# A change to a kernel

A Trainium2 kernel in raw Bass. Each change is traced through the code before it is run; then its result is given, and at the end why.

## The inputs

From the reference program:

~~~python
kernel_name = 'mk_hybrid_d1_jaxref_r8_6f90a3'
~~~

The reference program's inputs, by name, type and shape:

~~~text
L0_attn_a_x: float32 [4, 1024, 128]
L0_attn_a_w_attn: float32 [256, 128]
L0_attn_a_b_attn: float32 [256]
L0_attn_a_w_k2: float32 [128, 128]
L0_attn_a_b_k2: float32 [128]
L0_attn_a_w_proj: float32 [128, 128]
L0_attn_a_b_proj: float32 [128]
L0_attn_b_W_in: float32 [128, 512]
L0_attn_b_conv_w: float32 [256, 1, 4]
L0_attn_b_conv_b: float32 [256]
L0_attn_b_W_x: float32 [256, 96]
L0_attn_b_W_dt: float32 [64, 256]
L0_attn_b_b_dt: float32 [256]
L0_attn_b_A_log: float32 [256, 16]
L0_attn_b_D: float32 [256]
L0_attn_b_W_out: float32 [256, 128]
L0_ffn_sw1: float32 [128, 256]
L0_ffn_sw2: float32 [128, 256]
L0_ffn_sw3: float32 [256, 128]
L0_ffn_ew1: float32 [8, 128, 256]
L0_ffn_ew2: float32 [8, 128, 256]
L0_ffn_ew3: float32 [8, 256, 128]
L0_ffn_rw: float32 [128, 8]
L0_ffn_rb: float32 [8]
~~~

## The kernel

This version passes the check below. Parts that the changes do not touch are left out, as marked.

~~~python
from contextlib import ExitStack
import concourse.bass as bass
from concourse import mybir
ALU = mybir.AluOpType
ACT = mybir.ActivationFunctionType
AX = mybir.AxisListType
F32 = mybir.dt.float32
BF16 = mybir.dt.bfloat16
I32 = mybir.dt.int32
P = 128
B, T, D = 4, 1024, 128
N = B * T
HEADS, HD = 16, 8
GH = 4
GPB = HEADS // GH
GROUPS = B * GPB
BLK = T // P
PARTS = 3
COMBOS = PARTS * PARTS
KROWS = COMBOS * HD
# ... lines 21 to 24 left out
UNIT = 512
UPT = UNIT // P
ds = bass.ds
class Mem:
    def __init__(self, nc, ctx, stage):
        self.nc, self.ctx, self.stage, self.sems = nc, ctx, stage, []
    def sb(self, name, shape, dt=F32):
        return self.ctx.enter_context(self.nc.sbuf_tensor(f"{self.stage}_{name}", shape, dt))
    def ps(self, name, shape, dt=F32):
        return self.ctx.enter_context(self.nc.psum_tensor(f"{self.stage}_{name}", shape, dt))
    def sem(self, name):
        self.sems.append(self.ctx.enter_context(self.nc.semaphore(f"{self.stage}_{name}")))
        return self.sems[-1]
# ... lines 38 to 43 left out
    def pair(self, name):
        return [self.sem(f"{name}{k}") for k in range(2)]
class Turns:
    def __init__(self, eng, name, strides, room=4, first=0):
        self.eng = eng
        self.kept = {s: eng.alloc_register(f"{name}_turn_x{s}") for s in strides}
        self.scratch = [eng.alloc_register(f"{name}_value{n}") for n in range(room)]
        self.held = {}
        for s, r in self.kept.items():
            eng.reg_mov(r, s * first)
    def step(self):
        self.held = {}
        for s, r in self.kept.items():
            self.eng.reg_add(r, r, s)
    def at(self, stride, c):
        if c == 0:
            return self.kept[stride]
        if (stride, c) in self.held:
            return self.held[stride, c]
        if len(self.held) == len(self.scratch):
            r = self.held.pop(next(iter(self.held)))
        else:
            r = self.scratch[len(self.held)]
        self.held[stride, c] = r
        self.eng.reg_add(r, self.kept[stride], c)
        return r
class Linear:
    def __init__(self, turns, i, a=1, b=0):
        self.turns, self.i, self.a, self.b = turns, i, a, b
    def __mul__(self, n):
        return Linear(self.turns, self.i, self.a * n, self.b * n)
    def __add__(self, n):
        return Linear(self.turns, self.i, self.a, self.b + n)
    def __sub__(self, n):
        return self + -n
def now(v):
    return v.turns.at(v.a, v.b) if isinstance(v, Linear) else v
def constants(nc, m, dram):
    c = {}
    c["ident"] = m.sb("ident", [P, P])
# ... lines 84 to 86 left out
    c["strict"] = m.sb("strict", [P, GH, P])
    c["same_head"] = m.sb("same_head", [P, P])
    zrow = m.sb("zrow", [1, D])
    filled, made, zero_stored = m.sem("filled"), m.sem("made"), m.sem("zero_stored")
    with nc.Block() as block:
        @block.gpsimd
        def _(pool):
# ... lines 94 to 108 left out
            for d in range(HD):
                nc.gpsimd.affine_select(out=heads, in_=heads, compare_op=ALU.not_equal, fill=1.0, base=-GH * d,
                                        pattern=[[-GH * HD, GPB], [-1, GH], [0, HD]], channel_multiplier=1).then_inc(made, 1)
                pool.wait_ge(made, 6 + d)
        @block.sync
        def _(sp):
            sp.wait_ge(filled, 7)
            sp.dma_start(dram["xn"][N:N + 1, :], zrow[:]).then_inc(zero_stored, 16)
            sp.wait_ge(zero_stored, 16)
    return c
def project(nc, dram, c, a):
    with ExitStack() as ctx:
        m = Mem(nc, ctx, "proj")
        wrow = m.sb("wrow", [P, 3, P])
        wT = m.sb("wT", [P, 3, P])
        brow = m.sb("brow", [1, 3, P])
# ... lines 125 to 127 left out
        x = [m.sb(f"x{k}", [P, UPT, D]) for k in range(2)]
        stats = m.sb("stats", [P, UPT, 6])
        mv = [m.sb(f"mv{k}", [P, UPT, 2]) for k in range(2)]
        veps = m.sb("veps", [P, UPT])
        power = m.sb("power", [P, UPT])
        rstd = [m.sb(f"rstd{k}", [P, UPT]) for k in range(2)]
        xn = [m.sb(f"xn{k}", [P, UPT, D]) for k in range(2)]
# ... lines 135 to 142 stand in the diff
        w_loaded, w_turned, w_ready = m.sem("w_loaded"), m.sem("w_turned"), m.sem("w_ready")
        bias_ready, ones_ready = m.sem("bias_ready"), m.sem("ones_ready")
        veps_ready, passed = m.pair("veps"), m.sem("passed")
        x_loaded, stat, mean, rstd_ready, xn_ready = (m.pair(n) for n in ("x_loaded", "stat", "mean", "rstd", "xn_ready"))
        vp_ready, xT_made, xT_ready, mm_done = (m.pair(n) for n in ("vp_ready", "xT_made", "xT_ready", "mm_done"))
        q_ready, k_ready, ka_ready, qa_ready = (m.pair(n) for n in ("q_ready", "k_ready", "ka_ready", "qa_ready"))
        part1, rest1, part2, part3 = (m.pair(n) for n in ("part1", "rest1", "part2", "part3"))
        xn_stored, vp_stored, f_stored, parts_stored = (m.pair(n) for n in ("xn_st", "vp_st", "f_st", "parts_st"))
        def unit_of(t, i, k):
            at = ds(i * T + k * UNIT, UNIT) if not isinstance(i, int) else slice(i * T + k * UNIT, i * T + (k + 1) * UNIT)
# ... lines 153 to 155 left out
        with nc.Block() as block:
            @block.sync
            def _(sp):
                sp.dma_start(wrow[:, 0:2, :], a["w_attn"].rearrange("(j p) d -> p j d", p=P)).then_inc(w_loaded, 16)
                sp.dma_start(wrow[:, 2, :], a["w_k2"]).then_inc(w_loaded, 16)
                sp.dma_start(brow[:, 0:2, :], a["b_attn"].rearrange("(o j p) -> o j p", o=1, p=P)).then_inc(w_loaded, 16)
                sp.dma_start(brow[:, 2, :], a["b_k2"].rearrange("(o p) -> o p", o=1)).then_inc(w_loaded, 16)
                for k in range(2):
                    sp.dma_start(x[k][:], a["x"][k * UNIT:(k + 1) * UNIT, :].rearrange("(j p) d -> p j d", p=P)).then_inc(x_loaded[k], 16)
                def stores(i, k, more):
                    sp.wait_ge(xn_ready[k], i * UPT + UPT)
                    sp.dma_start(unit_of(dram["xn"], i, k), xn[k][:]).then_inc(xn_stored[k], 16)
                    if more:
                        sp.dma_start(x[k][:], unit_of(a["x"], i + 1, k)).then_inc(x_loaded[k], 16)
                    sp.wait_ge(vp_ready[k], i + 1)
                    sp.dma_start(unit_of(dram["vp"], i, k), vp[k][:].rearrange("p j h d -> p j (h d)")).then_inc(vp_stored[k], 16)
                def store_parts(i, k):
                    for s in range(PARTS):
                        sp.wait_ge((part1, part2, part3)[s][k], i + 1)
# ... lines 175 to 190 left out
            def _(dve):
                dve.wait_ge(w_loaded, 64)
                for j in range(3):
                    nc.vector.tensor_copy(bperm[:, j, :].rearrange("p (g d h) -> p g d h", g=GPB, h=GH),
                                          brow[:, j, :].rearrange("p (g h d) -> p g d h", g=GPB, h=GH)).then_inc(w_ready, 1)
                dve.wait_ge(w_turned, 1)
                nc.vector.tensor_copy(bias[:], psw[:, 3 * P:3 * P + 3]).then_inc(w_ready, 1)
                for j in range(3):
                    nc.vector.tensor_copy(wT[:, j, :].rearrange("p (g d h) -> p g d h", g=GPB, h=GH),
                                          psw[:, j * P:(j + 1) * P].rearrange("p (g h d) -> p g d h", g=GPB, h=GH)).then_inc(w_ready, 1)
                dve.wait_ge(w_ready, 7)
                nc.vector.tensor_scalar(sbias[:, 1:2], bias[:, 1:2], 1.0, None, ALU.mult).then_inc(bias_ready, 1)
                nc.vector.tensor_scalar(sbias[:, 0:1], bias[:, 0:1], SCALE, None, ALU.mult).then_inc(bias_ready, 1)
                nc.vector.tensor_scalar(sbias[:, 2:3], bias[:, 2:3], SCALE * 0.02, None, ALU.mult).then_inc(bias_ready, 1)
                def means(i, k):
                    dve.wait_ge(x_loaded[k], i * 16 + 16)
# ... lines 207 to 213 left out
                    dve.sem_inc(passed, 1)
                    for j in range(UPT):
                        nc.vector.bn_aggr(mv[k][:, j, :], stats[:, j, :]).then_inc(mean[k], 1)
                def normalise(i, k):
                    dve.wait_ge(rstd_ready[k], i + 1)
                    dve.wait_ge(xT_made[k], i)
                    dve.wait_ge(vp_ready[k], i)
                    dve.wait_ge(xn_stored[k], i * 16)
                    for j in range(UPT):
                        nc.vector.tensor_scalar(xn[k][:, j, :], x[k][:, j, :], mv[k][:, j, 0:1], rstd[k][:, j:j + 1],
                                                ALU.subtract, ALU.mult).then_inc(xn_ready[k], 1)
                def split_first(i, k):
# ... lines 226 to 239 stand in the diff
                with dve.Fori(0, B - 1) as i:
                    for k in range(2):
                        normalise(*ahead(i, k))
                        means(i + 1, k)
                        split_first(i, k)
                normalise(B - 1, 1)
                for k in range(2):
                    split_first(B - 1, k)
            @block.tensor
            def _(pe):
                pe.wait_ge(w_loaded, 64)
                for j in range(3):
                    turned = nc.tensor.transpose(psw[:, j * P:(j + 1) * P], wrow[:, j, :], c["ident"][:])
                pe.wait_ge(w_ready, 3)
                for j in range(3):
                    turned = nc.tensor.matmul(psw[:, 3 * P + j:3 * P + j + 1],
                                              bperm[:, j, :],
                                              c["ident"][0:1, 0:1], start=True, stop=True)
                turned.then_inc(w_turned, 1)
                pe.wait_ge(w_ready, 7)
                with pe.Fori(0, B) as i:
                    for k in range(2):
                        pe.wait_ge(xn_ready[k], i * UPT + UPT)
                        pe.wait_ge(xT_ready[k], i)
                        for j in range(UPT):
                            turned = nc.tensor.transpose(psx[k][:, j * P:(j + 1) * P], xn[k][:, j, :], c["ident"][:])
# ... lines 266 to 269 left out
                        pe.wait_ge(ka_ready[1 - k], i + k)
# ... lines 271 to 342 left out
STACKS = 4
RING = 4
SROWS = KROWS + PARTS
def rows_of(u):
    ch, j = UNITS[u]
    at = max(j * P, ch * QW)
# ... lines 349 to 360 left out
    for half in range(2):
# ... lines 362 to 368 left out
ROWT = row_tiles()
# ... lines 370 to 375 left out
def slot_costs():
# ... lines 377 to 380 left out
    for s, (u, heads) in enumerate(STEPS):
        half = len(heads) // 2 * rows_of(u)[1]
# ... lines 383 to 387 left out
    total, at, out = sum(cost[q] for q in slots), 0, {}
    for q in slots:
        at += cost[q]
        done = sum(len(v) for v in out.values())
# ... lines 392 to 412 left out
RPP = len(ORDER)
# ... lines 414 to 425 left out
def nth(g, x):
    if not isinstance(g, int):
        return g * RPP + (FIRST - 1 + x + 1)
    before = sum(kept(p, q) for p in range(g) for q in range(RPP))
# ... lines 430 to 435 left out
def attention(nc, dram, c):
    with ExitStack() as ctx:
        m = Mem(nc, ctx, "attn")
        qs = [m.sb(f"qs{k}", [SROWS, GH, T], BF16) for k in range(STACKS)]
        ks = [m.sb(f"ks{k}", [SROWS, GH, T], BF16) for k in range(STACKS)]
# ... lines 441 to 455 left out
        filled, passed, ones_ready, ones_stored = (m.sem(n) for n in ("filled", "passed", "ones_ready", "ones_st"))
        q_loaded, k_loaded = ([m.sem(f"{n}{k}") for k in range(STACKS)] for n in ("q_ld", "k_ld"))
        v_loaded, v_wide = m.pair("v_ld"), m.sem("v_wide")
# ... lines 459 to 464 left out
        split = [dram["parts"][q * PARTS:(q + 1) * PARTS].rearrange("s b (g d h) t -> (b g) s d (h t)", g=GPB, h=GH) for q in range(2)]
        yar = dram["yar"].rearrange("g (c j p) n -> g c p j n", c=2, p=P)
        def load_stack(sp, g, k):
            for s in range(PARTS):
                at = s * PARTS * HD
                sp.dma_start(ks[k][at:at + PARTS * HD], split[1][g]).then_inc(k_loaded[k], 16)
                sp.dma_start(qs[k][at:at + PARTS * HD],
                             split[0][g, s].unsqueeze(0).broadcast_to([PARTS, HD, GH * T])).then_inc(q_loaded[k], 16)
# ... lines 473 to 479 left out
        def row_tile(k, n, loads, bank, free):
# ... lines 481 to 485 left out
            blk, half, heads, w = ROWT[n]
# ... lines 487 to 507 left out
                done = nc.tensor.transpose(ps_rows[bank][:, b * P:(b + 1) * P], o[ch][:, b * P:(b + 1) * P], c["ident"][:])
# ... lines 509 to 540 left out
        def max_tile(g, n, bank, nth_done):
# ... lines 542 to 544 left out
            blk, half, heads, w = ROWT[n]
# ... lines 546 to 634 left out
        def widen(pool, g, k, loads):
            pool.wait_ge(v_loaded[k % 2], now(loads * 16))
            if not isinstance(g, int) or g >= 2:
                pool.wait_ge(pv_done, now((g - 1) * UPG))
            pool.sem_inc(passed, 1)
            nc.gpsimd.tensor_copy(vw[k % 2][:, :, :, 0:HD + 1].rearrange("p j h n -> p (j h) n"),
                                  vc[k % 2][:].rearrange("p j (h n) -> p (j h) n", h=GH)).then_inc(v_wide, 1)
# ... lines 642 to 664 left out
        with nc.Block() as block:
# ... lines 666 to 731 left out
            def _(act):
                act_group(act, 0, 0, False)
                turns = Turns(act, "attn_act", ATTN_STRIDES)
                with act.Fori(0, rounds) as turn:
                    i = Linear(turns, turn)
                    for k in range(4):
                        act_group(act, i * 4 + (k + 1), (k + 1) % 4, True)
                    turns.step()
# ... lines 740 to 743 left out
            def _(pool):
                for k in range(2):
                    nc.gpsimd.memset(vw[k][:], 0.0).then_inc(filled, 1)
                pool.wait_ge(filled, 2)
                widen(pool, 0, 0, 1)
                pool_group(pool, 0, 0, True, 1)
                turns = Turns(pool, "attn_pool", ATTN_STRIDES)
                with pool.Fori(0, rounds) as turn:
                    i = Linear(turns, turn)
                    for k in range(4):
                        pool_group(pool, i * 4 + (k + 1), (k + 1) % 4, True, i * 2 + ((k + 2) // 2 + 1))
                    turns.step()
                for g in range(GROUPS - 3, GROUPS):
# ... lines 757 to 964 stand in the diff
TILES_IN = N // P
SUB = 2
ROWS = SUB * P
TILES_EX = TOP * N // ROWS + EXPERTS
REGION = N + ROWS
EW = 2 * HIDDEN + HC * D
IDLE = EXPERTS * REGION
FULL = TOP * N // ROWS
ROWS_EX = IDLE + (TILES_EX - FULL) * ROWS
PADS = EXPERTS + TILES_EX - FULL
XROW = D + 2
TOKEN, GATE = D, D + 1
PADROW = TOP * N
# ... lines 978 to 981 left out
def unit_no(i, k):
    return slice(i * 2 + k, i * 2 + k + 1) if isinstance(i, int) else ds(i * 2 + k, 1)
def past(s, n):
    return not isinstance(s, int) or s >= n
def ffn(nc, dram, c, a, stage, src, dst):
    with ExitStack() as ctx:
# ... lines 988 to 993 left out
        w_loaded = m.sem("w_ld")
# ... lines 995 to 999 left out
def route(nc, dram, c, a, stage, src, w, w_loaded, count, t):
    with ExitStack() as ctx:
# ... lines 1002 to 1004 left out
        ones, before = m.sb("ones", [P, P], BF16), m.sb("before", [P, P], BF16)
# ... lines 1006 to 1009 left out
        xn = [m.sb(f"xn{k}", [P, TOP, UPT, XROW]) for k in range(2)]
# ... lines 1011 to 1031 left out
        s_loaded, ready, passed, counted = m.sem("s_ld"), m.sem("ready"), m.sem("passed"), m.sem("counted")
        x_loaded, xr_loaded, xT_made, stored = m.pair("x_ld"), m.pair("xr_ld"), m.sem("xT_made"), m.pair("stored")
# ... lines 1034 to 1124 left out
                done = nc.tensor.transpose(ps_x[:, j * P:(j + 1) * P], xn[k][:, 0, j, 0:D], c["ident"][:])
# ... lines 1126 to 1217 left out
                nc.vector.tensor_copy(before[:], c["strict"][:, 0, :]).then_inc(ready, 1)
# ... lines 1219 to 1337 left out
def make_table(nc, dve, t, count, step_dve, tabled):
    tiles, tilesi, ends, starts, onesv = t["tiles"], t["tilesi"], t["ends"], t["starts"], t["onesv"]
    tile, enum, begun, over, mine, rows, idle = (t[n] for n in ("tile", "enum", "begun", "over", "mine", "rows", "idle"))
    eid, first, at_expert, firsti = t["eid"], t["first"], t["at_expert"], t["firsti"]
# ... lines 1342 to 1367 left out
def run_experts(nc, dram, c, stage, w, w_loaded, t, base, base_loaded):
    with ExitStack() as ctx:
# ... lines 1370 to 1380 left out
        step, passed = m.sem("step"), m.sem("passed")
# ... lines 1382 to 1465 left out
                            done = nc.tensor.transpose(ps_x[q % 2][:, j * P:(j + 1) * P], x[q][:, j, 0:D], c["ident"][:])
# ... lines 1467 to 1513 left out
        both = [m.sb(f"both{k}", [P, UNIT]) for k in range(2)]
        out = [m.sb(f"out{u}", [P, UNIT]) for u in range(units)]
        y_loaded = [m.sem(f"y_ld{u}") for u in range(units)]
        both_ready, out_ready, stored = m.sem("both"), m.sem("out"), m.sem("stored")
# ... lines 1518 to 1544 left out
def routing_scratch(nc, m, dram, stages):
    for name, shape, dt in (("ex", (ROWS_EX, XROW), F32), ("ey", (PADROW + PADS * ROWS, D), F32), ("base", (N, D), F32)):
        dram[name] = nc.dram_tensor(f"{name}_dram", shape, dt).ap()
# ... lines 1548 to 1551 left out
CH = INNER // P
# ... lines 1553 to 1559 left out
def scan(nc, dram, c, a, kept, dst):
    with ExitStack() as ctx:
        m = Mem(nc, ctx, "ssm")
        win, wconv = m.sb("win", [P, 2 * INNER]), m.sb("wconv", [P, TAPS, INNER])
        half = [m.sb(f"half{n}", [P, UPT, D]) for n in range(TOP)]
# ... lines 1565 to 1573 left out
        xn, xr = m.sb("xn", [P, UPT, D]), m.sb("xr", [P, UPT, D])
# ... lines 1575 to 1593 left out
        ps_y = [m.ps(f"ps_y{ch}", [P, UNIT]) for ch in range(CH)]
        w_loaded, w_ready, filled, passed, passed_sp, a_ready = (m.sem(n) for n in ("w_ld", "w_ready", "filled", "passed", "passed_sp", "a_ready"))
        x_loaded, stat, mean, veps_ready, rstd_ready, xn_ready = (m.pair(n) for n in ("x_ld", "stat", "mean", "veps", "rstd", "xn"))
# ... lines 1597 to 1602 left out
        dbx_done, scan_done, hc_done, y_done = (m.pair(n) for n in ("dbx", "scan", "hc", "y_done"))
# ... lines 1604 to 1615 left out
                done = nc.tensor.transpose(ps_m[:, j * P:(j + 1) * P], xn[:, j, :], c["ident"][:])
# ... lines 1617 to 1762 left out
                nc.tensor.matmul(ps_y[ch][:], c["ident"][:], hc[ch][r % 2][:], start=r == 0, stop=r == STATES - 1).then_inc(y_done[k], 1)
# ... lines 1764 to 1778 left out
        def core_dve(dve, i, k, n):
# ... lines 1780 to 1789 left out
            for ch in range(CH):
# ... lines 1791 to 1793 left out
                if k == 0:
                    state, start = h0[ch][:, n, :], 0.0
                else:
# ... lines 1797 to 1800 left out
                    state, start = h1[ch][:, n % 2, :], h0[ch][:, n, UNIT - 1:UNIT]
                nc.vector.tensor_tensor_scan(state, decay[ch][n % 2][:], ps_d[ch][:], start, ALU.mult, ALU.add).then_inc(scan_done[k], 1)
        def core_pool(pool, i, k, n):
            pool.wait_ge(c_kept[k], now(i * STATES + n + 1))
            for ch in range(CH):
# ... lines 1806 to 1810 left out
                state = h0[ch][:, n, :] if k == 0 else h1[ch][:, n % 2, :]
# ... lines 1812 to 1832 left out
        def add_x(dve, i, k):
            dve.wait_ge(o_done[k], now(i + 1))
            dve.wait_ge(xr_loaded[k], now(i * 16 + 16))
            dve.wait_ge(out_stored[1 - k], now((i + k) * 16))
            nc.vector.tensor_tensor(out[:].rearrange("p j d -> p (j d)"), ps_m[:], xr[:].rearrange("p j d -> p (j d)"), ALU.add).then_inc(out_ready[k], 1)
# ... lines 1838 to 1876 left out
        with nc.Block() as block:
# ... lines 1878 to 1978 left out
            def _(pool):
                nc.gpsimd.memset(power[:], -0.5).then_inc(filled, 1)
                nc.gpsimd.memset(pick[:], 0.0).then_inc(filled, 1)
                sum_pool(pool, 0, 0)
                pool.wait_ge(filled, 3)
                prepare_pool(pool, 0, 0, 1)
                for s in range(PARTS):
                    nc.gpsimd.affine_select(out=pick[:], in_=pick[:], compare_op=ALU.not_equal, fill=1.0, base=-BC * s,
                                            pattern=[[-1, BC], [0, P]], channel_multiplier=1).then_inc(filled, 1)
                    pool.wait_ge(filled, 4 + s)
                pool.sem_inc(filled, 1)
                pool_unit(pool, 0, 0, True)
                turns = Turns(pool, "ssm_pool", SCAN_STRIDES)
                with pool.Fori(0, last) as turn:
                    i = Linear(turns, turn)
                    pool_unit(pool, i, 1, True)
                    pool_unit(pool, i + 1, 0, True)
                    turns.step()
                pool_unit(pool, last, 1, False)
        m.clear()
def build(nc, x, w_attn, b_attn, w_k2, b_k2, w_proj, b_proj, W_in, conv_w, conv_b, W_x, W_dt, b_dt, A_log, D_skip, W_out,
          sw1, sw2, sw3, ew1, ew2, ew3, rw, rb, y):
    rows = x.rearrange("b t d -> (b t) d")
# ... lines 2002 to 2008 stand in the diff
    with ExitStack() as ctx:
        m = Mem(nc, ctx, "const")
        c = constants(nc, m, dram)
        routing_scratch(nc, m, dram, ("ffn1", "ffn2"))
        project(nc, dram, c, {"x": rows, "w_attn": w_attn, "b_attn": b_attn, "w_k2": w_k2, "b_k2": b_k2})
        attention(nc, dram, c)
        memory(nc, dram, c, {"x": rows, "w_proj": w_proj, "b_proj": b_proj})
        ffn(nc, dram, c, experts, "ffn1", dram["x1"], None)
        scan(nc, dram, c, {"W_in": W_in, "conv_w": conv_w, "conv_b": conv_b, "W_x": W_x, "W_dt": W_dt, "b_dt": b_dt,
                           "A_log": A_log, "D": D_skip, "W_out": W_out}, x2, x3)
# ... lines 2019 to 2041 left out
~~~

## The check

Each version is built for the chip and then run in the instruction-level simulator with its race detector on. The run must end, and the outputs must be finite and agree with the reference within bounds. A version can fail by a data race, a semaphore race, a deadlock, NaN or inf, wrong values, a read of memory that it has not written, or a refusal by the build. The simulator fills memory that was never written with NaN and refuses most reads of bytes that still belong to an earlier tile.

## Change 1, to the kernel above

~~~diff
--- before.py
+++ after.py
@@ -135,8 +135,8 @@
         vp = [m.sb(f"vp{k}", [P, UPT, HEADS, HD + 1]) for k in range(2)]
         xnT = [m.sb(f"xnT{k}", [P, UNIT]) for k in range(2)]
         f = [m.sb(f"f{k}", [P, 4, UNIT]) for k in range(2)]
-        r = [m.sb(f"r{k}", [P, 4, UNIT]) for k in range(2)]
-        parts = [m.sb(f"parts{k}", [P, 4, PARTS, UNIT], BF16) for k in range(2)]
+        r = [m.sb(f"r{k}", [P, 2, UNIT]) for k in range(2)]
+        parts = [m.sb(f"parts{k}", [P, 2, PARTS, UNIT], BF16) for k in range(2)]
         psw = m.ps("psw", [P, UNIT])
         psx = [m.ps(f"psx{k}", [P, UNIT]) for k in range(2)]
         psq = [m.ps(f"psq{j}", [P, UNIT]) for j in range(3)]
@@ -226,14 +226,12 @@
                     dve.wait_ge(q_ready[k], i + 1)
                     nc.vector.scalar_tensor_tensor(f[k][:, 2, :], f[k][:, 0, :], 0.02, f[k][:, 0, :],
                                                    ALU.mult, ALU.min).then_inc(qa_ready[k], 1)
-                    dve.wait_ge(qa_ready[k], i + 1)
                     dve.wait_ge(k_ready[k], i + 1)
-                    dve.wait_ge(ka_ready[k], i + 1)
                     dve.wait_ge(parts_stored[k], i * 16)
-                    nc.vector.tensor_copy(parts[k][:, :, 0, :], f[k][:]).then_inc(part1[k], 1)
+                    nc.vector.tensor_copy(parts[k][:, :, 0, :], f[k][:, 0:2, :]).then_inc(part1[k], 1)
                     dve.wait_ge(part1[k], i + 1)
                     dve.wait_ge(part3[k], i)
-                    nc.vector.tensor_tensor(r[k][:], f[k][:], parts[k][:, :, 0, :], ALU.subtract).then_inc(rest1[k], 1)
+                    nc.vector.tensor_tensor(r[k][:], f[k][:, 0:2, :], parts[k][:, :, 0, :], ALU.subtract).then_inc(rest1[k], 1)
                 for k in range(2):
                     means(0, k)
                 normalise(0, 0)
@@ -757,208 +755,243 @@
                     pool_group(pool, g, g % 4, g + 1 < GROUPS, (g + 1) // 2 + 1)
         m.clear()
 HALF = BLK // 2
-MEM_STRIDES = sorted({1, 2, 7, 8, 16, 32, 64, 2 * PARTS * 16, 2 * PARTS * 16})
+RTILES = 4
+AM_RING = 2
+BLOCKS = B * BLK
+HALVES = B * 2
 def memory(nc, dram, c, a):
     with ExitStack() as ctx:
         m = Mem(nc, ctx, "mem")
-        wrow, wT, wpad = m.sb("wrow", [P, P]), m.sb("wT", [P, P]), m.sb("wpad", [P, GPB, P])
+        wrow, wT = m.sb("wrow", [P, P]), m.sb("wT", [P, P])
         brow, bias2 = m.sb("brow", [P, P]), m.sb("bias2", [P, P])
-        qs = [m.sb(f"qs{k}", [KROWS, GH, T], BF16) for k in range(2)]
-        ks = [m.sb(f"ks{k}", [KROWS, GH, T], BF16) for k in range(2)]
-        yt, vs, e = m.sb("yt", [P, BLK, D]), m.sb("vs", [P, BLK, D]), m.sb("e", [P, BLK, D])
-        kaT, qaT, ka = m.sb("kaT", [P, T]), m.sb("qaT", [P, T]), m.sb("ka", [P, BLK, P])
-        yT = m.sb("yT", [P, T])
-        x, xb, x1 = m.sb("x", [P, BLK, D]), m.sb("xb", [P, BLK, D]), m.sb("x1", [P, BLK, D])
-        state = m.sb("state", [P, BLK, HEADS, 32])
-        am = [m.sb(f"am{s}", [P, GH, P]) for s in range(2)]
-        ymT = m.sb("ymT", [P, GPB, T])
-        ps_t, ps_state, ps_p = m.ps("ps_t", [P, T]), m.ps("ps_state", [P, P]), m.ps("ps_p", [P, HALF, P])
-        ps_a = [m.ps(f"ps_a{s}", [P, GH, P]) for s in range(2)]
-        ps_y = [m.ps(f"ps_y{s}", [P, HALF, P]) for s in range(2)]
-        w_loaded, w_turned, w_ready, w_spread, filled = (m.sem(n) for n in ("w_ld", "w_turned", "w_ready", "w_spread", "filled"))
-        bias_ready = m.sem("bias_ready")
-        y_loaded, v_loaded, ka_loaded, qa_loaded, x_loaded = (m.sem(n) for n in ("y_ld", "v_ld", "ka_ld", "qa_ld", "x_ld"))
-        qs_loaded, ks_loaded = m.pair("qs_ld"), m.pair("ks_ld")
-        e_ready, ka_turned, ka_ready, y_turned, yT_ready = (m.sem(n) for n in ("e_ready", "ka_turned", "ka_ready", "y_turned", "yT_ready"))
-        state_done, state_ready = m.sem("state_done"), m.sem("state_ready")
-        a_done, a_ready, y_done, ym_ready = (m.sem(n) for n in ("a_done", "a_ready", "y_done", "ym_ready"))
-        p_done, xb_ready, x1_ready, x1_stored, passed = (m.sem(n) for n in ("p_done", "xb_ready", "x1_ready", "x1_st", "passed"))
-        split = [dram["parts"][q * PARTS:(q + 1) * PARTS].rearrange("s b (g d h) t -> (b g) s d (h t)", g=GPB, h=GH) for q in (2, 3)]
+        qr = [m.sb(f"qr{k}", [P, GH, T]) for k in range(2)]
+        kr = [m.sb(f"kr{k}", [P, GH, T]) for k in range(2)]
+        kaT, qaT = ([m.sb(f"{n}{k}", [P, T]) for k in range(2)] for n in ("kaT", "qaT"))
+        yt, vs, e = ([m.sb(f"{n}{k}", [P, BLK, D]) for k in range(2)] for n in ("yt", "vs", "e"))
+        ew = [m.sb(f"ew{k}", [P, BLK, HEADS, 32]) for k in range(2)]
+        ka = [m.sb(f"ka{k}", [P, HALF, P]) for k in range(3)]
+        x, xb = ([m.sb(f"{n}{k}", [P, BLK, D]) for k in range(2)] for n in ("x", "xb"))
+        x1 = [m.sb(f"x1{k}", [P, HALF, D]) for k in range(2)]
+        state = [m.sb(f"state{k}", [P, P]) for k in range(2)]
+        am = [m.sb(f"am{s}", [P, RTILES, GPB, P]) for s in range(AM_RING)]
+        ysT = [m.sb(f"ysT{k}", [P, HALF, P]) for k in range(2)]
+        ps_a = [m.ps(f"ps_a{r}", [P, GPB, P]) for r in range(RTILES)]
+        ps_y = [m.ps(f"ps_y{k}", [P, HALF, P]) for k in range(2)]
+        ps_p = m.ps("ps_p", [P, HALF, P])
+        ps_s = m.ps("ps_s", [P, UNIT])
+        w_loaded, w_turned, w_ready, bias_ready = (m.sem(n) for n in ("w_ld", "w_turned", "w_ready", "bias_ready"))
+        r_loaded, y_loaded, v_loaded, ka_loaded, qa_loaded, x_loaded = (m.pair(n) for n in ("r_ld", "y_ld", "v_ld", "ka_ld", "qa_ld", "x_ld"))
+        x1_stored = m.pair("x1_st")
+        blank, e_ready, ew_ready, ka_turned, ka_ready = (m.sem(n) for n in ("blank", "e_ready", "ew_ready", "ka_turned", "ka_ready"))
+        state_done, state_ready, a_done, a_ready, y_done = (m.sem(n) for n in ("state_done", "state_ready", "a_done", "a_ready", "y_done"))
+        ys_ready, p_done, xb_ready, x1_ready, passed, passed_sp = (m.sem(n) for n in ("ys_ready", "p_done", "xb_ready", "x1_ready", "passed", "passed_sp"))
+        feature = [dram["fT"][q].rearrange("(g d r) (b t) -> b r d g t", g=GPB, d=HD, b=B) for q in range(2)]
         yar = dram["yar"].rearrange("(b g) (j p) n -> b g p j n", b=B, p=P)
-        def load_stack(sp, i, hg):
-            k = hg % 2
-            sp.wait_ge(a_done, i * 32 + (hg - 1) * 8 if hg >= 2 else i * 32)
-            for s in range(PARTS):
-                at = s * PARTS * HD
-                sp.dma_start(qs[k][at:at + PARTS * HD],
-                             split[0][i * GPB + hg, s].unsqueeze(0).broadcast_to([PARTS, HD, GH * T])).then_inc(qs_loaded[k], 16)
-                sp.dma_start(ks[k][at:at + PARTS * HD], split[1][i * GPB + hg]).then_inc(ks_loaded[k], 16)
-        def products(i, hg, b):
-            t, k = hg * BLK + b, hg % 2
+        def load_batch(sp, i):
+            k = i % 2
+            if i >= 2:
+                sp.wait_ge(a_done, (i - 1) * BLK)
+            for r in range(RTILES):
+                sp.dma_start(kr[k][32 * r:32 * r + HD], feature[1][i, r]).then_inc(r_loaded[k], 16)
+                sp.dma_start(qr[k][32 * r:32 * r + HD], feature[0][i, r]).then_inc(r_loaded[k], 16)
+            if i >= 2:
+                sp.wait_ge(ka_turned, (i - 1) * 2)
+            sp.dma_start(kaT[k][:], dram["fT"][1, :, i * T:(i + 1) * T]).then_inc(ka_loaded[k], 16)
+            if i >= 2:
+                sp.wait_ge(y_done, (i - 1) * BLK)
+                sp.wait_ge(e_ready, i - 1)
+                sp.sem_inc(passed_sp, 1)
+            for g in range(GPB):
+                sp.dma_start(yt[k][:, :, g * GH * HD:(g + 1) * GH * HD], yar[i, g]).then_inc(y_loaded[k], 16)
+            sp.dma_start(vs[k][:], dram["xn"][i * T + 1:(i + 1) * T + 1, :].rearrange("(j p) d -> p j d", p=P)).then_inc(v_loaded[k], 16)
+            sp.dma_start(qaT[k][:], dram["fT"][0, :, i * T:(i + 1) * T]).then_inc(qa_loaded[k], 16)
+            if i >= 2:
+                sp.wait_ge(xb_ready, i - 1)
+            sp.dma_start(x[k][:], a["x"][i * T:(i + 1) * T, :].rearrange("(j p) d -> p j d", p=P)).then_inc(x_loaded[k], 16)
+        def products(t):
+            i, b = t // BLK, t % BLK
+            k = i % 2
             if b == 0:
-                nc.tensor.wait_ge(qs_loaded[k], now(i * (2 * PARTS * 16) + (hg // 2 + 1) * PARTS * 16))
-                nc.tensor.wait_ge(ks_loaded[k], now(i * (2 * PARTS * 16) + (hg // 2 + 1) * PARTS * 16))
-            nc.tensor.wait_ge(a_ready, now(i * 32 + t - 1) if t else now(i * 32))
-            for h in range(GH):
-                done = nc.tensor.matmul(ps_a[t % 2][:, h, :], ks[k][:, h, b * P:(b + 1) * P], qs[k][:, h, b * P:(b + 1) * P],
-                                        start=True, stop=True)
+                nc.tensor.wait_ge(r_loaded[k], (i // 2 + 1) * 2 * RTILES * 16)
+            nc.tensor.wait_ge(a_ready, t * RTILES)
+            for g in range(GPB):
+                for r in range(RTILES):
+                    at = slice(32 * r, 32 * r + HD)
+                    done = nc.tensor.matmul(ps_a[r][:, g, :], kr[k][at, g, b * P:(b + 1) * P], qr[k][at, g, b * P:(b + 1) * P],
+                                            start=True, stop=True)
             done.then_inc(a_done, 1)
-        def outputs(i, hg, b):
-            t, half = hg * BLK + b, b // HALF
-            out = ps_y[half][:, b % HALF, :]
-            if b % HALF == 0:
-                if hg:
-                    nc.tensor.wait_ge(ym_ready, now(i * 8 + hg * 2 - 1 + half))
-                else:
-                    nc.tensor.wait_ge(ym_ready, now(i * 8))
-            if hg == 0 and b:
-                nc.tensor.wait_ge(state_ready, now(i * 7 + b))
-            nc.tensor.matmul(out, state[:, b, hg * GH:(hg + 1) * GH, :].rearrange("p h n -> p (h n)"), qaT[:, b * P:(b + 1) * P],
-                             start=True, stop=False)
-            nc.tensor.wait_ge(a_ready, now(i * 32 + t + 1))
-            for h in range(GH):
-                at = (hg * GH + h) * HD
-                done = nc.tensor.matmul(out[32 * h:32 * h + HD], e[:, b, at:at + HD], am[t % 2][:, h, :], start=False, stop=True)
+        def outputs(t):
+            i, b, half = t // BLK, t % BLK, t // HALF
+            k = i % 2
+            out = ps_y[half % 2][:, b % HALF, :]
+            if b == 0:
+                nc.tensor.wait_ge(y_loaded[k], (i // 2 + 1) * GPB * 16)
+                nc.tensor.wait_ge(qa_loaded[k], (i // 2 + 1) * 16)
+            if b % HALF == 0 and half >= 2:
+                nc.tensor.wait_ge(ys_ready, half - 1)
+            nc.tensor.matmul(out, yt[k][:, b, :], c["ident"][:], start=True, stop=False, skip_group_check=True)
+            if b:
+                nc.tensor.wait_ge(state_ready, i * (BLK - 1) + b)
+                nc.tensor.matmul(out, state[b % 2][:], qaT[k][:, b * P:(b + 1) * P], start=False, stop=False, skip_group_check=True)
+            else:
+                nc.tensor.wait_ge(ew_ready, (i + 1) * GH)
+            for r in range(RTILES):
+                nc.tensor.wait_ge(a_ready, t * RTILES + r + 1)
+                for g in range(GPB):
+                    done = nc.tensor.matmul(out[32 * g:32 * g + 32], ew[k][:, b, g * GH + r, :], am[t % AM_RING][:, r, g, :],
+                                            start=False, stop=r == RTILES - 1, skip_group_check=True)
             done.then_inc(y_done, 1)
-        def add_state(i, b):
+        def turn_ka(half):
+            if half % 2 == 0:
+                nc.tensor.wait_ge(ka_loaded[half // 2 % 2], (half // 4 + 1) * 16)
+            if half:
+                nc.tensor.wait_ge(ka_ready, half)
+            else:
+                nc.tensor.wait_ge(w_ready, 1)
+            if half >= 3:
+                nc.tensor.wait_ge(x1_ready, half - 2)
+            for b in range(HALF):
+                at = (half % 2 * HALF + b) * P
+                done = nc.tensor.transpose(ps_p[:, b, :], kaT[half // 2 % 2][:, at:at + P], c["ident"][:])
+            done.then_inc(ka_turned, 1)
+        def add_state(t):
+            i, b = t // BLK, t % BLK
+            nc.tensor.wait_ge(ka_ready, t // HALF + 1)
             if b == 0:
-                nc.tensor.wait_ge(e_ready, now(i * 1 + 1))
-                nc.tensor.wait_ge(ka_ready, now(i * 1 + 1))
-            nc.tensor.wait_ge(state_ready, now(i * 7 + b))
-            nc.tensor.matmul(ps_state[:], ka[:, b, :], e[:, b, :], start=b == 0, stop=True,
-                             skip_group_check=b > 0).then_inc(state_done, 1)
+                nc.tensor.wait_ge(e_ready, i + 1)
+            nc.tensor.wait_ge(state_ready, i * (BLK - 1) + b)
+            nc.tensor.matmul(ps_s[:, 0:P], ka[t // HALF % 3][:, b % HALF, :], e[i % 2][:, b, :], start=b == 0, stop=True,
+                             skip_group_check=True).then_inc(state_done, 1)
+        def project_half(half):
+            nc.tensor.wait_ge(ys_ready, half + 1)
+            nc.tensor.wait_ge(ka_ready, min(half + 3, HALVES))
+            nc.tensor.wait_ge(x1_ready, half)
+            for b in range(HALF):
+                done = nc.tensor.matmul(ps_p[:, b, :], ysT[half % 2][:, b, :], wT[:], start=True, stop=True)
+            done.then_inc(p_done, 1)
+        def make_e(dve, i):
+            k, n = i % 2, i // 2
+            dve.wait_ge(v_loaded[k], n * 16 + 16)
+            dve.wait_ge(y_loaded[k], (n + 1) * GPB * 16)
+            if i >= 2:
+                dve.wait_ge(state_done, (i - 1) * (BLK - 1))
+                dve.wait_ge(ew_ready, (i - 1) * GH)
+            nc.vector.tensor_tensor(e[k][:], vs[k][:], yt[k][:], ALU.subtract).then_inc(e_ready, 1)
+        def mask_products(dve, t):
+            dve.wait_ge(a_done, t + 1)
+            if t >= AM_RING:
+                dve.wait_ge(y_done, t - AM_RING + 1)
+            for r in range(RTILES):
+                nc.vector.tensor_tensor(am[t % AM_RING][:, r], ps_a[r][:], c["strict"][:], ALU.mult).then_inc(a_ready, 1)
+        def mask_state(dve, t):
+            i, b = t // BLK, t % BLK
+            dve.wait_ge(state_done, i * (BLK - 1) + b + 1)
+            if t:
+                dve.wait_ge(y_done, t)
+            nc.vector.tensor_tensor(state[(b + 1) % 2][:], ps_s[:, 0:P], c["same_head"][:], ALU.mult).then_inc(state_ready, 1)
+        def add_x(dve, half):
+            i = half // 2
+            dve.wait_ge(p_done, half + 1)
+            dve.wait_ge(xb_ready, i + 1)
+            if half >= 2:
+                dve.wait_ge(x1_stored[half % 2], half // 2 * 16)
+            at = half % 2 * HALF
+            nc.vector.tensor_tensor(x1[half % 2][:], ps_p[:], xb[i % 2][:, at:at + HALF, :], ALU.add).then_inc(x1_ready, 1)
         with nc.Block() as block:
             @block.sync
             def _(sp):
                 sp.dma_start(wrow[:], a["w_proj"]).then_inc(w_loaded, 16)
                 sp.dma_start(brow[:], a["b_proj"].rearrange("(o n) -> o n", o=1).broadcast_to([P, P])).then_inc(w_loaded, 16)
-                with sp.Fori(0, B) as i:
-                    sp.wait_ge(ka_turned, i)
-                    sp.dma_start(kaT[:], dram["fT"][1, :, ds(i * T, T)]).then_inc(ka_loaded, 16)
-                    sp.wait_ge(e_ready, i)
-                    sp.sem_inc(passed, 1)
-                    sp.dma_start(vs[:], dram["xn"][ds(i * T + 1, T), :].rearrange("(j p) d -> p j d", p=P)).then_inc(v_loaded, 16)
-                    sp.wait_ge(y_turned, i)
-                    for g in range(GPB):
-                        sp.dma_start(yt[:, :, g * GH * HD:(g + 1) * GH * HD], yar[i, g]).then_inc(y_loaded, 16)
-                    sp.wait_ge(y_done, i * 32)
-                    sp.sem_inc(passed, 1)
-                    sp.dma_start(qaT[:], dram["fT"][0, :, ds(i * T, T)]).then_inc(qa_loaded, 16)
-                    load_stack(sp, i, 0)
-                    load_stack(sp, i, 1)
-                    sp.wait_ge(xb_ready, i)
-                    sp.dma_start(x[:], a["x"][ds(i * T, T), :].rearrange("(j p) d -> p j d", p=P)).then_inc(x_loaded, 16)
-                    load_stack(sp, i, 2)
-                    load_stack(sp, i, 3)
+                for i in range(B):
+                    load_batch(sp, i)
             @block.tensor
             def _(pe):
                 pe.wait_ge(w_loaded, 32)
-                nc.tensor.transpose(ps_t[:, 0:P], wrow[:], c["ident"][:]).then_inc(w_turned, 1)
-                pe.wait_ge(w_ready, 1)
-                pe.wait_ge(filled, 2)
-                turns = Turns(pe, "mem_pe", MEM_STRIDES)
-                with pe.Fori(0, B) as turn:
-                    i = Linear(turns, turn)
-                    pe.wait_ge(ka_loaded, now(i * 16 + 16))
-                    pe.wait_ge(yT_ready, now(i * 1))
-                    for b in range(BLK):
-                        done = nc.tensor.transpose(ps_t[:, b * P:(b + 1) * P], kaT[:, b * P:(b + 1) * P], c["ident"][:])
-                    done.then_inc(ka_turned, 1)
-                    pe.wait_ge(qa_loaded, now(i * 16 + 16))
-                    for t in range(GPB * BLK):
-                        products(i, t // BLK, t % BLK)
-                        if t < BLK - 1:
-                            add_state(i, t)
-                        if t == 0:
-                            pe.wait_ge(y_loaded, now(i * 64 + 64))
-                            for b in range(BLK):
-                                done = nc.tensor.transpose(ps_t[:, b * P:(b + 1) * P], yt[:, b, :], c["ident"][:])
-                            done.then_inc(y_turned, 1)
-                        if t:
-                            outputs(i, (t - 1) // BLK, (t - 1) % BLK)
-                    outputs(i, GPB - 1, BLK - 1)
-                    pe.wait_ge(yT_ready, now(i * 1 + 1))
-                    pe.wait_ge(w_spread, HEADS * 16)
-                    for half in range(2):
-                        pe.wait_ge(ym_ready, now(i * 8 + 7 + half))
-                        pe.wait_ge(x1_ready, now(i * 2 + half))
-                        for b in range(half * HALF, (half + 1) * HALF):
-                            out = ps_p[:, b % HALF, :]
-                            nc.tensor.matmul(out, yT[:, b * P:(b + 1) * P], wT[:], start=True, stop=False)
-                            for hg in range(GPB):
-                                done = nc.tensor.matmul(out, ymT[:, hg, b * P:(b + 1) * P], wpad[:, hg, :], start=False, stop=hg == GPB - 1)
-                        done.then_inc(p_done, 1)
-                    turns.step()
+                nc.tensor.transpose(ps_p[:, 0, :], wrow[:], c["ident"][:]).then_inc(w_turned, 1)
+                products(0)
+                turn_ka(0)
+                for t in range(BLOCKS):
+                    if t + 1 < BLOCKS:
+                        products(t + 1)
+                    outputs(t)
+                    if t % BLK < BLK - 1:
+                        add_state(t)
+                    if t % HALF == 1 and t // HALF + 1 < HALVES:
+                        turn_ka(t // HALF + 1)
+                    if t % HALF == 2 and t >= HALF:
+                        project_half(t // HALF - 1)
+                project_half(HALVES - 1)
             @block.vector
             def _(dve):
-                nc.vector.memset(wpad[:], 0.0).then_inc(filled, 1)
-                nc.vector.memset(state[:], 0.0).then_inc(filled, 1)
-                dve.wait_ge(w_turned, 1)
-                nc.vector.tensor_copy(wT[:], ps_t[:, 0:P]).then_inc(w_ready, 1)
-                dve.wait_ge(w_loaded, 32)
-                nc.vector.tensor_scalar(bias2[:], brow[:], 2.0, None, ALU.mult).then_inc(bias_ready, 1)
-                dve.wait_ge(filled, 2)
-                turns = Turns(dve, "mem_dve", MEM_STRIDES)
-                with dve.Fori(0, B) as turn:
-                    i = Linear(turns, turn)
-                    dve.wait_ge(v_loaded, now(i * 16 + 16))
-                    dve.wait_ge(y_loaded, now(i * 64 + 64))
-                    dve.wait_ge(y_done, now(i * 32))
-                    nc.vector.tensor_tensor(e[:], vs[:], yt[:], ALU.subtract).then_inc(e_ready, 1)
-                    for t in range(GPB * BLK):
-                        dve.wait_ge(a_done, now(i * 32 + t + 1))
-                        if t >= 2:
-                            dve.wait_ge(y_done, now(i * 32 + t - 1))
-                        nc.vector.tensor_tensor(am[t % 2][:], ps_a[t % 2][:], c["strict"][:], ALU.mult).then_inc(a_ready, 1)
-                        if t < BLK - 1:
-                            dve.wait_ge(state_done, now(i * 7 + t + 1))
-                            nc.vector.tensor_tensor(state[:, t + 1, :, 0:HD], ps_state[:].rearrange("p (h d) -> p h d", d=HD),
-                                                    c["same_head"][:].rearrange("p (h d) -> p h d", d=HD), ALU.mult).then_inc(state_ready, 1)
-                    for half in range(2):
-                        dve.wait_ge(p_done, now(i * 2 + half + 1))
-                        dve.wait_ge(xb_ready, now(i * 1 + 1))
-                        dve.wait_ge(x1_stored, now(i * 32 + half * 16))
-                        nc.vector.tensor_tensor(x1[:, half * HALF:(half + 1) * HALF, :], ps_p[:], xb[:, half * HALF:(half + 1) * HALF, :],
-                                                ALU.add).then_inc(x1_ready, 1)
-                    turns.step()
+                mask_products(dve, 0)
+                make_e(dve, 0)
+                for t in range(BLOCKS):
+                    if t + 1 < BLOCKS:
+                        mask_products(dve, t + 1)
+                    if t % BLK < BLK - 1:
+                        mask_state(dve, t)
+                    if t % HALF == 2 and t >= HALF:
+                        add_x(dve, t // HALF - 1)
+                    if t % BLK == 3 and t // BLK + 1 < B:
+                        make_e(dve, t // BLK + 1)
+                add_x(dve, HALVES - 1)
             @block.scalar
             def _(act):
-                def batch(i, turn):
-                    act.wait_ge(ka_turned, now(i * 1 + 1))
-                    act.wait_ge(state_done, now(i * 7))
-                    nc.scalar.activation(ka[:].rearrange("p j n -> p (j n)"), ps_t[:], ACT.Copy).then_inc(ka_ready, 1)
-                    act.wait_ge(y_turned, now(i * 1 + 1))
-                    act.wait_ge(p_done, now(i * 2))
-                    nc.scalar.activation(yT[:], ps_t[:], ACT.Copy).then_inc(yT_ready, 1)
-                    if isinstance(i, int):
-                        act.wait_ge(w_ready, 1)
-                        act.wait_ge(filled, 2)
-                        for h in range(HEADS):
-                            at = 32 * (h % GH)
-                            act.dma_start(wpad[at:at + HD, h // GH, :], wT[h * HD:(h + 1) * HD, :]).then_inc(w_spread, 16)
-                    for hg in range(GPB):
-                        for half in range(2):
-                            act.wait_ge(y_done, now(i * 32 + (hg * BLK + (half + 1) * HALF)))
-                            nc.scalar.activation(ymT[:, hg, half * HALF * P:(half + 1) * HALF * P],
-                                                 ps_y[half][:].rearrange("p j n -> p (j n)"), ACT.Copy).then_inc(ym_ready, 1)
-                    for half in range(2):
-                        at = turn * T + half * HALF * P
-                        act.wait_ge(x1_ready, now(i * 2 + (half + 1)))
-                        act.dma_start(dram["x1"][slice(at, at + HALF * P) if isinstance(at, int) else ds(at, HALF * P), :].rearrange("(j p) d -> p j d", p=P),
-                                      x1[:, half * HALF:(half + 1) * HALF, :]).then_inc(x1_stored, 16)
-                batch(0, 0)
-                turns = Turns(act, "mem_act", MEM_STRIDES, first=1)
-                with act.Fori(1, B) as turn:
-                    batch(Linear(turns, turn), turn)
-                    turns.step()
-                act.wait_ge(x1_stored, B * 32)
+                def keep_ka(half):
+                    act.wait_ge(ka_turned, half + 1)
+                    if half >= 3:
+                        before = half - 2
+                        act.wait_ge(state_done, before // 2 * (BLK - 1) + (HALF if before % 2 else 0))
+                    nc.scalar.activation(ka[half % 3][:], ps_p[:], ACT.Copy).then_inc(ka_ready, 1)
+                def keep_y(half):
+                    act.wait_ge(y_done, (half + 1) * HALF)
+                    if half >= 2:
+                        act.wait_ge(p_done, half - 1)
+                    nc.scalar.activation(ysT[half % 2][:], ps_y[half % 2][:], ACT.Copy).then_inc(ys_ready, 1)
+                def store_x1(half):
+                    act.wait_ge(x1_ready, half + 1)
+                    act.dma_start(dram["x1"][half * HALF * P:(half + 1) * HALF * P, :].rearrange("(j p) d -> p j d", p=P),
+                                  x1[half % 2][:]).then_inc(x1_stored[half % 2], 16)
+                act.wait_ge(w_turned, 1)
+                nc.scalar.activation(wT[:], ps_p[:, 0, :], ACT.Copy).then_inc(w_ready, 1)
+                keep_ka(0)
+                for half in range(HALVES):
+                    if half + 1 < HALVES:
+                        keep_ka(half + 1)
+                    if half >= 1:
+                        store_x1(half - 1)
+                    keep_y(half)
+                store_x1(HALVES - 1)
+                for k in range(2):
+                    act.wait_ge(x1_stored[k], HALVES // 2 * 16)
             @block.gpsimd
             def _(pool):
+                def widen(i):
+                    k = i % 2
+                    pool.wait_ge(e_ready, i + 1)
+                    if i >= 2:
+                        pool.wait_ge(y_done, (i - 1) * BLK)
+                    pool.sem_inc(passed, 1)
+                    for r in range(GH):
+                        nc.gpsimd.tensor_copy(ew[k][:].rearrange("p j (g h) n -> p j g h n", h=GH)[:, :, :, r, r * HD:(r + 1) * HD],
+                                              e[k][:].rearrange("p j (g h d) -> p j g h d", g=GPB, h=GH)[:, :, :, r, :]).then_inc(ew_ready, 1)
+                def add_bias(i):
+                    pool.wait_ge(x_loaded[i % 2], i // 2 * 16 + 16)
+                    if i >= 2:
+                        pool.wait_ge(x1_ready, (i - 1) * 2)
+                    pool.sem_inc(passed, 1)
+                    nc.gpsimd.tensor_tensor(xb[i % 2][:], x[i % 2][:], bias2[:].unsqueeze(1).broadcast_to([P, BLK, P]), ALU.add).then_inc(xb_ready, 1)
+                for k in range(2):
+                    nc.gpsimd.memset(ew[k][:], 0.0).then_inc(blank, 1)
+                pool.wait_ge(blank, 2)
+                widen(0)
+                pool.wait_ge(w_loaded, 32)
+                nc.gpsimd.tensor_scalar(bias2[:], brow[:], 2.0, 1.0, ALU.mult, ALU.mult).then_inc(bias_ready, 1)
                 pool.wait_ge(bias_ready, 1)
-                with pool.Fori(0, B) as i:
-                    pool.wait_ge(x_loaded, i * 16 + 16)
-                    pool.wait_ge(x1_ready, i * 2)
-                    nc.gpsimd.tensor_tensor(xb[:], x[:], bias2[:].unsqueeze(1).broadcast_to([P, BLK, P]), ALU.add).then_inc(xb_ready, 1)
+                add_bias(0)
+                for i in range(1, B):
+                    widen(i)
+                    add_bias(i)
         m.clear()
 EXPERTS, HIDDEN, TOP = 8, 256, 2
 HC = HIDDEN // P
@@ -2002,7 +2035,7 @@
     def scratch(name, shape, dt=F32):
         return nc.dram_tensor(name, shape, dt).ap()
     dram = {"xn": scratch("xn_dram", (N + 1, D)), "vp": scratch("vp_dram", (N, HEADS * (HD + 1))),
-            "fT": scratch("fT_dram", (2, P, N)), "parts": scratch("parts_dram", (4 * PARTS, B, P, T), BF16),
+            "fT": scratch("fT_dram", (2, P, N)), "parts": scratch("parts_dram", (2 * PARTS, B, P, T), BF16),
             "yar": scratch("yar_dram", (16, T, 32)), "x1": scratch("x1_dram", (N, D))}
     x2, x3 = scratch("x2_dram", (N, D)), scratch("x3_dram", (N, D))
     experts = {"sw1": sw1, "sw2": sw2, "sw3": sw3, "ew1": ew1, "ew2": ew2, "ew3": ew3, "rw": rw, "rb": rb}
~~~

### Trace

1. Hunks in diff order.
- `project` buffers: `r` becomes [P,2,512] and `parts` [P,2,3,512] BF16.
- `split_first`: the DVE waits on `qa_ready` and `ka_ready` go. `part1` and `rest1` work on `f[k][:, 0:2, :]`.
- `memory`: rewritten, with row-tiled fp32 products, zero-widened `ew`, new PSUM tiles `ps_a[4]`, `ps_y[2]`, `ps_p` and `ps_s`, new semaphores, and unrolled loops on every engine.
- `build`: the `parts` DRAM tensor shrinks from 12 to 6 planes.

2. `split_first`. The copy reads `f[k][:,0]` and `f[k][:,1]`, covered by `q_ready` and `k_ready` at i+1. Slot 2 is written by the preceding DVE instruction and is not read here, so its removed wait guards nothing in this function. Slot 3 is no longer read either. Is the store of `f` to `fT` still ordered after slots 2 and 3? That store and its waits lie in lines 271 to 342, left out, so this cannot be settled here. The shapes [P,2,512] agree among `f[:,0:2]`, `parts[:, :, 0, :]` and `r`.

3. `parts` readers. `attention` takes `q in range(2)`, planes 0 to 5 of 6. The old reader of q=2,3 was `memory`, and its `split` is removed. In bounds.

4. Space in `memory`, KiB per partition: weights and biases 2, `qr` and `kr` 64, `kaT` and `qaT` 16, `yt`, `vs`, `e` 24, `ew` 32, `ka` 6, `x` and `xb` 16, `x1` 4, `state` 1, `am` 16, `ysT` 4. The sum is 185. Printed constants add 3.5; a few unseen ones remain. The usable size is about 208, so a gap of about 19 remains. PSUM: 4+2+1+1 = 8 banks, each tile at most 2 KiB. It is exactly full.

5. Layout of features. `bperm` and `wT` in `project` order rows as (g d h). `feature` splits "(g d r)", so `feature[1][i, r]` is [8,4,1024] and fits `kr[k][32*r:32*r+8]`. Products give `ps_a[r][:, g, :]` = head 4g+r, [s,t]. PE reads only the eight loaded partitions of each strip. The Trainium skill's TensorE page allows row tiles starting at 0/32/64/96.

6. Do row tiles collide in a bank? The PSUM page warns that two TensorE writes from different row tiles in one bank collide. Row tile r writes only `ps_a[r]`, so each tile has its own bank. Each product is one start/stop matmul, so a later clear of bits in that bank loses no partial sum.

7. Accumulation in `ps_y`. `matmul(out, yt, ident, start=True)` writes all 128 partitions and 128 columns, setting their bits. The state matmul adds. Then `out[32*g:32*g+32]` adds `ew[..., g*GH+r, :]`, nonzero only in columns 8r to 8r+7, so head 4g+r lands at rows 32g+8r. This is the natural order `wT` expects. The next block's start clears the bank's bits, but the previous block's group is already complete. The value is y plus memory; projecting it once equals the former two projections, and `bias2` stays 2b.

8. `ew` bytes: both slots are zeroed and `blank` 2 is awaited. `widen` writes [P,8,4,8] from the same shape of `e`, four increments per batch. `outputs(0)` waits for `ew_ready` 4, `outputs(8)` for 8. The rewrite at i=2 waits for `y_done` 8. `e[0]` is rewritten only after `state_done` 7 and `ew_ready` 4.

9. Start. PE transposes `wrow` into `ps_p`, then `products(0)` needs `r_loaded[0]` 128 = 8 DMAs times 16. `turn_ka(0)` waits for `w_ready` 1, after ACT read `ps_p`. At t=0 `products(1)` needs `a_ready` 4, given by `mask_products(0)`, which needs only `a_done` 1. `add_state(0)` needs `ka_ready` 1 and `e_ready` 1. DVE then does `mask_products(1)` (`a_done` 2) and `mask_state(0)` (`state_done` 1). No cycle.

10. `am` and `state` rings. `mask_products(t)` overwrites the slot of block t-2 and waits for `y_done` t-1. `mask_state(t)` writes `state[(b+1)%2]`, last read by block t-1, and waits for `y_done` t. At t=8 it writes slot 1, last read by block 7, with `y_done` 8. `ps_s` at t=8 waits for `state_ready` 7, all reads of batch 0.

11. `ps_p` is shared by turns and projections. PE order: turn 1 at t=1, turn 2 at 5, project 0 at 6, turn 3 at 9, project 1 at 10. Project 0 waits for `ka_ready` 3; turn 3 waits for `x1_ready` 1; project 1 waits for `ka_ready` 4. At the end turn 7 is at t=25 with `x1_ready` 5 (projections 0 to 4 were issued), project 6 at t=30 with `ka_ready` min(9,8)=8, and project 7 waits for `x1_ready` 7. Every reader is drained first.

12. `ka` ring of three: `keep_ka(3)` overwrites half 0 and waits for `state_done` 4, `keep_ka(4)` for 7, `keep_ka(5)` for 11. Those are exactly the ends of halves 0, 1, 2.

13. Could ACT block PE? In trip h=2 ACT does `keep_ka(3)` (turn at t=9), `store_x1(1)` (needs project 1 at t=10, which needs `ys_ready` 2 from trip 1 and `ka_ready` 4 just given), then `keep_y(2)`. In the last trip `store_x1(6)` needs project 6, whose `ys_ready` 7 came in trip 6. `ysT` reuse is guarded by `p_done` half-1; `outputs(8)` reuses `ps_y[0]` after `ys_ready` 1. This closes.

14. SP, batch 2: `a_done` 8 frees `qr`/`kr`, `ka_turned` 2 frees `kaT`, `y_done` 8 and `e_ready` 1 free `yt`, `vs`, `qaT`, and `xb_ready` 1 frees `x`. DVE uses the loads at t=11 (`y_loaded[0]` 128), PE at t=13 (`ka_loaded[0]` 32). Batch 3 needs `y_done` 16, met at t=15 before `make_e(3)` at t=19. Each slot's increments for a later batch start only after the consumers passed the earlier wait, so partial counts cannot mix.

15. Pool: `add_bias(2)` waits for `x1_ready` 2, so `xb[0]` is free; `widen(3)` needs `e_ready` 4 at t=19, and `add_bias(3)` needs `x1_ready` 4 at t=18. `add_x(2)` waits for `x1_stored[0]` 16, from ACT's trip 1. Completion of the last matmul stands for earlier ones, since that page states MATMULs complete in program order.

16. Weighing. No printed line shows a fault. The riskiest new access is the shared `ps_p`; it is closed by the waits on `w_ready`, `ka_ready` and `x1_ready` in `turn_ka` and `project_half`, among them `wait_ge(ka_ready, min(half + 3, HALVES))` and `wait_ge(x1_ready, half - 2)`. The row-tiled writes are closed by one bank per r. What remains is the unseen `fT` store after the dropped `ka_ready` wait, and the unseen constants in SBUF. The forecast is a pass.

Verdict before the run: it passes the check (chance of passing: 82 in 100).

### Result

The version passed the check. It also gave the right result on a Trainium2 chip.

## Why change 1 passed

A near version failed with a data race:

~~~text
PsumBankConflict: PSUM bank conflict (core 0): PE WRITE(mem_ps_p) and the earlier Activation READ(mem_ps_p) both use PSUM bank 6, partitions 0-31, and nothing orders them: the earlier instruction is Activation instruction #413 and engine PE is only synchronized with Activation instructions through #412.
Prior Instruction I-7389 : ACT Activation wait:S[mem_ka_turned]>=3 out=[dt.float32@mem_ka2_set:[[512, 128], [1, 512]]] in=[dt.float32@mem_ps_p_set:[[512, 128], [1, 512]], 0, 1, 0] func=ActivationFunctionType.Copy  update:S[mem_ka_ready]++1
[cut]
~~~

From that version to this one (the hunks that bear on the fault; 4 others are left out):

~~~diff
--- before.py
+++ after.py
@@ -864,5 +865,5 @@
         def project_half(half):
             nc.tensor.wait_ge(ys_ready, half + 1)
-            nc.tensor.wait_ge(ka_ready, min(half + 2, HALVES))
+            nc.tensor.wait_ge(ka_ready, min(half + 3, HALVES))
             nc.tensor.wait_ge(x1_ready, half)
             for b in range(HALF):
~~~

The change was most likely to break at `ps_p`, one PSUM tile that holds both the turned `kaT` blocks and the projections. `turn_ka(t // HALF + 1)` runs at `t % HALF == 1` and `project_half(t // HALF - 1)` one block later. So turn 2 is issued at t=5 and project 0 at t=6. ACT's third `keep_ka`, half 2, reads that turn, and its increment takes `ka_ready` to 3. In general project h follows turn h+2, whose read is finished at `ka_ready` h+3. The wait `min(half + 3, HALVES)` asks for exactly that; turn 7 is the last, so 8 is enough for projects 6 and 7.

The near version waited for `min(half + 2, HALVES)`, which is 2 for project 0. Its message shows the gap: the ACT read waits for `mem_ka_turned` >= 3 and writes `mem_ka2`. That is half 2, and PE was synchronized with ACT only through #412, one instruction before #413.

The rule comes from the message and from the PSUM page of the Trainium skill: a TensorE write and a ScalarE read of one bank and quadrant must be ordered. In the other direction, `wait_ge(x1_ready, half - 2)` in `turn_ka` and `wait_ge(x1_ready, half)` in `project_half` hold PE until DVE has read the earlier projection.

The trace in hindsight. Step 11 decided it: it interleaved the turns and projections on `ps_p` and found project 0 at t=6 behind turn 2, needing `ka_ready` 3. The near version's message confirms that this count is the critical one. The recounts hold: 185 KiB in `memory`, `ka` ring waits of 4, 7 and 11, and turn 7 at t=25 with `x1_ready` 5. Step 2 left the `fT` store open on omitted lines, and step 4 left some constants unseen. The pass settles in the simulator that neither breaks this version, and the chip run gave the right result.

To carry over. When one PSUM tile serves two producers on PE with readers on different engines, list the PE writes in issue order and check that each write waits for the reader count of the write just before it, including one issued ahead for a later half.
